# A change to a kernel

A Trainium2 kernel in raw Bass. Each change is traced through the code before it is run; then its result is given, and at the end why.

## The inputs

From the reference program:

~~~python
kernel_name = 'mk_seq_preln_d2_jaxref_r8_9247a7'
~~~

The reference program's inputs, by name, type and shape:

~~~text
L0_attn_x: float32 [16, 512, 128]
L0_attn_Wq: float32 [128, 128]
L0_attn_bq: float32 [128]
L0_attn_Wk: float32 [128, 128]
L0_attn_bk: float32 [128]
L0_attn_Wv: float32 [128, 128]
L0_attn_bv: float32 [128]
L0_attn_Wo: float32 [128, 128]
L0_attn_bo: float32 [128]
L0_ffn_rw1: float32 [128, 512]
L0_ffn_rb1: float32 [512]
L0_ffn_rw2: float32 [512, 8]
L0_ffn_rb2: float32 [8]
L0_ffn_W1: float32 [8, 128, 512]
L0_ffn_b1: float32 [8, 512]
L0_ffn_W2: float32 [8, 512, 128]
L0_ffn_b2: float32 [8, 128]
L1_attn_w_qkv: float32 [128, 3072]
L1_attn_w_out: float32 [1024, 128]
L1_attn_b_out: float32 [128]
L1_attn_logit_scale: float32 [16, 1, 1]
L1_ffn_phi_w: float32 [2048, 128]
L1_ffn_phi_b: float32 [2048]
L1_ffn_expert_w: float32 [64, 128, 128]
L1_ffn_expert_b: float32 [64, 128]
~~~

## The kernel

This version passes the check below. Parts that the changes do not touch are left out, as marked.

~~~python
import math
from contextlib import ExitStack
import concourse.bass as bass
from concourse import mybir
ALU = mybir.AluOpType
ACT = mybir.ActivationFunctionType
AX = mybir.AxisListType
F32 = mybir.dt.float32
BF16 = mybir.dt.bfloat16
F16 = mybir.dt.float16
F32R = mybir.dt.float32r
P = 128
D = 128
BATCHES = 16
SEQ = 512
TILES = SEQ // P
HEADS = 16
# ... lines 18 to 32 left out
FIRST_MAX_HEAD = 4
MAX_UNITS = [(qt, h, max(1, 4 // (qt + 1))) for qt in range(TILES) for h in range(0, HEADS, max(1, 4 // (qt + 1)))]
def order_of_work(front, back):
# ... lines 36 to 39 left out
    for h in range(HEADS):
# ... lines 41 to 45 left out
        if front and h >= FIRST_MAX_HEAD:
            done, left = h + 1 - FIRST_MAX_HEAD, HEADS - FIRST_MAX_HEAD
# ... lines 48 to 50 left out
def above_zero(eng, sem, value):
    if not isinstance(value, int) or value > 0:
        eng.wait_ge(sem, value)
# ... lines 54 to 57 left out
    def sb(self, name, shape, dt=F32):
        return self.ctx.enter_context(self.nc.sbuf_tensor(name, shape, dt))
# ... lines 60 to 68 left out
class LayerNorm:
    def __init__(self, mem, tag):
# ... lines 71 to 76 left out
        self.power = mem.sb(f"{tag}_power", [P, TILES])
# ... lines 78 to 82 left out
        self.ready = mem.sem(f"{tag}_ready")
    def set_up(self, nc, pool):
        nc.gpsimd.memset(self.power[:, :], -0.5).then_inc(self.power_ready, 1)
        nc.gpsimd.memset(self.eps[:, :], LN_EPS).then_inc(self.power_ready, 1)
        pool.wait_ge(self.power_ready, 2)
    def take_rstd(self, nc, pool, b):
        pool.wait_ge(self.mv_ready, b + 1)
        nc.gpsimd.tensor_tensor(self.var[:, :], self.mv[:, :, 1], self.eps[:, :], ALU.add).then_inc(self.var_ready, 1)
# ... lines 91 to 96 stand in the diff
        dve.wait_ge(self.stats_ready, b + 1)
        nc.vector.tensor_copy(self.carrier[:, :], self.stats[:, 0, 0:1])
# ... lines 99 to 104 stand in the diff
                                           ALU.subtract, ALU.mult)
        last.then_inc(self.ready, 1)
def stage_causal_attention(nc, X, ident, x_in, w, c):
    with ExitStack() as ctx:
        mem = Memory(nc, ctx)
        sb, ps, sem = mem.sb, mem.ps, mem.sem
# ... lines 111 to 119 left out
        xn = sb("a_xn", [P, TILES, D])
        xnT = sb("a_xnT", [D, SEQ])
        full = [sb(f"a_full_{n}", [P, SEQ]) for n in "qk"]
        rest = [sb(f"a_rest_{n}", [P, SEQ]) for n in "qk"]
        parts = [sb(f"a_parts_{n}", [P, 3, SEQ], BF16) for n in "qk"]
        heads_q = [sb(f"a_heads_q{i}", [ROWS, HEADS, SEQ], BF16) for i in range(2)]
        heads_k = [sb(f"a_heads_k{i}", [ROWS, HEADS, SEQ], BF16) for i in range(2)]
        parts_dram = nc.dram_tensor("a_parts_dram", [2, P, 3, SEQ], BF16).ap()
# ... lines 128 to 130 left out
        maxT = sb("a_maxT", [2 * HEADS, SEQ], BF16)
# ... lines 132 to 140 left out
        ln = LayerNorm(mem, "a_ln")
        x0_loaded, x_loaded, w_loaded = sem("a_x0_loaded"), sem("a_x_loaded"), sem("a_w_loaded")
        ones_ready = sem("a_ones_ready")
        xnT_made, xnT_ready = sem("a_xnT_made"), sem("a_xnT_ready")
        q_made, k_made = sem("a_q_made"), sem("a_k_made")
        made = [q_made, k_made]
# ... lines 147 to 157 left out
        v_made, v_ready = sem("a_v_made"), sem("a_v_ready")
# ... lines 159 to 170 left out
        with nc.Block() as block:
# ... lines 172 to 179 left out
            def _(sp):
                sp.dma_start(X[:, 0:TILES, :], x_view[:, 0:TILES, :]).then_inc(x0_loaded, 16)
# ... lines 182 to 187 left out
                sp.dma_start(X[:, TILES:, :], x_view[:, TILES:, :]).then_inc(x_loaded, 16)
# ... lines 189 to 208 left out
            def _(pool):
# ... lines 210 to 229 left out
            def _(dve):
# ... lines 231 to 233 left out
                def norm_group(b, j):
# ... lines 235 to 242 left out
                    nc.vector.tensor_tensor(dst, out[:, :, :, 0:HD],
                                            rsum[:, :, :].unsqueeze(3).to_broadcast([P, TILES, GROUP, HD]),
                                            ALU.mult).then_inc(heads_out_ready, 1)
                def add_to_x(b):
                    dve.wait_ge(proj_made, b + 1)
                    rows = X[:, bass.ds(TILES * b, TILES), :]
# ... lines 249 to 294 left out
            def _(act):
# ... lines 296 to 343 left out
            def _(pe):
# ... lines 345 to 348 left out
                def project(b):
                    pe.wait_ge(heads_out_ready, GROUPS * (b + 1))
                    for t in range(TILES):
                        last = nc.tensor.transpose(ps_misc[:, t * P:(t + 1) * P], heads_out[:, t, :], ident[:, :])
                    last.then_inc(outT_made, 1)
                    pe.wait_ge(outT_ready, b + 1)
                    for t in range(TILES):
                        dst = ps_misc[:, t * D:(t + 1) * D]
                        mm(dst, outT[:, t * P:(t + 1) * P], wo[:, :], start=True, stop=False)
                        last = mm(dst, ones[0:1, :], bo[:, :], start=False, stop=True)
                    last.then_inc(proj_made, 1)
# ... lines 360 to 385 left out
                def attend(bb, j):
                    seen = GROUPS * bb + j
                    pe.wait_ge(exp_a_done, HEADS * bb + (j + 1) * GROUP)
                    pe.wait_ge(exp_b_done, HEADS * bb + (j + 1) * GROUP)
                    above_zero(pe, group_out_ready, seen - 1)
                    for kt in range(TILES):
                        for g in range(GROUP):
                            h = j * GROUP + g
                            last = mm(ps_out[g * GW:(g + 1) * GW, j % 2, kt * P:SEQ], v[:, kt, h * GW:(h + 1) * GW],
                                      probs[j % 2][:, g, ST_AT[kt]:ST_AT[kt] + SEQ - kt * P],
                                      start=(kt == 0), stop=(kt == TILES - 1))
                    last.then_inc(av_done, 1)
# ... lines 398 to 462 left out
def stage_experts(nc, X, ident, w, c):
    with ExitStack() as ctx:
        mem = Memory(nc, ctx)
        sb, ps, sem = mem.sb, mem.ps, mem.sem
# ... lines 467 to 474 left out
        xn = sb("b_xn", [P, TILES, D])
        xnT = sb("b_xnT", [D, SEQ])
# ... lines 477 to 492 left out
        ln = LayerNorm(mem, "b_ln")
        w_loaded, ones_ready = sem("b_w_loaded"), sem("b_ones_ready")
        xnT_made, xnT_ready = sem("b_xnT_made"), sem("b_xnT_ready")
# ... lines 496 to 512 left out
        with nc.Block() as block:
            @block.sync
            def _(sp):
# ... lines 516 to 518 left out
            def _(pool):
# ... lines 520 to 525 left out
            def _(dve):
                def rows(b):
# ... lines 528 to 582 left out
                def add_bias(b):
                    dve.wait_ge(bias_made, b + 1)
                    dve.wait_ge(added, ADDS * b + BIAS_AFTER + 1)
                    x = X[:, bass.ds(TILES * b, TILES), :]
                    nc.vector.tensor_tensor(x, ps_rows[:, :].rearrange("p (t d) -> p t d", t=TILES), x, ALU.add)\
                        .then_inc(added, 1)
                def batch(b, last):
# ... lines 590 to 592 left out
                    for e in range(EXPERTS):
# ... lines 594 to 598 left out
                        if e == ROWS_AFTER and not last:
                            dve.wait_ge(xnT_made, b + 1)
# ... lines 601 to 608 left out
            def _(act):
# ... lines 610 to 615 left out
                def rows_to_sbuf(b):
                    act.wait_ge(xnT_made, b + 1)
                    above_zero(act, hidden_made, FF_TILES * UNITS * b)
                    nc.scalar.activation(xnT[:, :], ps_rows[:, :], ACT.Copy).then_inc(xnT_ready, 1)
                def batch(b, last):
# ... lines 621 to 624 left out
                    for u in range(2, UNITS):
                        rectify(b, u)
                        if u == BIAS_AFTER + 2:
                            act.wait_ge(gateT_made, b + 1)
                            nc.scalar.activation(gateT[:, :], ps_rows[0:EXPERTS, :], ACT.Copy).then_inc(gateT_ready, 1)
# ... lines 630 to 638 left out
            def _(pe):
                mm = nc.tensor.matmul
                def turn_rows(b):
                    pe.wait_ge(ln.ready, b + 1)
# ... lines 643 to 645 left out
                    last.then_inc(xnT_made, 1)
# ... lines 647 to 686 left out
                def batch(b, last):
                    pe.wait_ge(xnT_ready, b + 1)
# ... lines 689 to 701 left out
                with pe.Fori(1, BATCHES - 1) as b:
                    batch(b, False)
                batch(BATCHES - 1, True)
CHEADS = 16
CHD = 64
CINNER = CHEADS * CHD
PAIR_TILES = CINNER // P
NORM_FLOOR = 1e-12
MAX_SCALE = 100.0
LOG_MAX_SCALE = math.log(MAX_SCALE)
# ... lines 712 to 724 stand in the diff
        sb, ps, sem = mem.sb, mem.ps, mem.sem
        w_qk = [sb(f"c_w_qk{n}", [D, 2 * CINNER], F32R) for n in ("_high", "_low")]
        w_v = [sb(f"c_w_v{n}", [D, CINNER], F32R) for n in ("_high", "_low")]
        w_out = sb("c_w_out", [VC, CHEADS, D + 1])
        b_out = sb("c_b_out", [P, D])
        log_scale = sb("c_log_scale", [P, CHEADS])
        scale = sb("c_scale", [P, CHEADS])
# ... lines 732 to 739 stand in the diff
        inverse = [sb(f"c_inverse{i}", [P, BANK_HEADS]) for i in range(2)]
        qkT = [sb(f"c_qkT{i}_high", [P, QK_TILES, SEQ], F16) for i in range(2)]
        qkT_low = [sb(f"c_qkT{i}_low", [P, QK_TILES, SEQ], F16) for i in range(2)]
        v = [sb(f"c_v{i}", [P, TILES, CHEADS, VC]) for i in range(2)]
        probs = [sb(f"c_probs{i}", [P, TILES, SEQ]) for i in range(2)]
        w_qk_in, w_v_in = probs[0][:, :, :].rearrange("p t k -> p (t k)"), probs[1][:, 0:2, :].rearrange("p t k -> p (t k)")
        outT = [sb(f"c_outT{i}", [VC, SEQ]) for i in range(2)]
# ... lines 747 to 749 left out
        ps_front = ps("c_ps_front", [P, 512])
        ps_y = ps("c_ps_y", [P, 2, 512])
        ln = LayerNorm(mem, "c_ln")
        w_loaded, set_up = sem("c_w_loaded"), sem("c_set_up")
        w_high_ready, w_ready = sem("c_w_high_ready"), sem("c_w_ready")
        xnT_high_ready, qkT_high_ready = sem("c_xnT_high_ready"), sem("c_qkT_high_ready")
        limited, scale_ready, shifted, shift_ready = sem("c_limited"), sem("c_scale_ready"), sem("c_shifted"), sem("c_shift_ready")
        xnT_made, xnT_ready, bias_added = sem("c_xnT_made"), sem("c_xnT_ready"), sem("c_bias_added")
        tile_made, raw_ready, square_ready = sem("c_tile_made"), sem("c_raw_ready"), sem("c_square_ready")
        norm2_ready, limited_ready, inverse_ready, unit_ready, turned, qkT_ready = (
            sem("c_norm2_ready"), sem("c_limited_ready"), sem("c_inverse_ready"), sem("c_unit_ready"), sem("c_turned"), sem("c_qkT_ready"))
        v_made, v_ready = sem("c_v_made"), sem("c_v_ready")
        scores_made, exp_done = sem("c_scores_made"), sem("c_exp_done")
        out_made, outT_ready = sem("c_out_made"), sem("c_outT_ready")
        act_outT_ready = sem("c_act_outT_ready")
        y_made, rsum_ready, y_added = sem("c_y_made"), sem("c_rsum_ready"), sem("c_y_added")
        loads = [(w_qk_in, w["qkv"][:, 0:2 * CINNER]), (w_v_in, w["qkv"][:, 2 * CINNER:]),
# ... lines 767 to 780 stand in the diff
                for dst, src in loads:
                    sp.dma_start(dst, src).then_inc(w_loaded, 16)
            @block.gpsimd
            def _(pool):
                nc.gpsimd.memset(power[:, :], -0.5).then_inc(set_up, 1)
                for i in range(2):
                    nc.gpsimd.memset(v[i][:, :, :, CHD:VC], 1.0).then_inc(set_up, 1)
                ln.set_up(nc, pool)
                pool.wait_ge(set_up, 3)
                pool.wait_ge(w_loaded, 16 * len(loads))
                def normalise(b):
                    ln.take_rstd(nc, pool, b)
                    pool.wait_ge(ln.ready, b + 1)
# ... lines 794 to 848 stand in the diff
                                            AX.X, ALU.add).then_inc(norm2_ready, 1)
                    dve.wait_ge(norm2_ready, seen + 1)
                    nc.vector.tensor_scalar(norm2[i % 2][:, :], norm2[i % 2][:, :], NORM_FLOOR ** 2, UNIT ** -2, ALU.max, ALU.mult)\
# ... lines 852 to 868 stand in the diff
                    nc.vector.reciprocal(rsum[:, t % 2:t % 2 + 1], ps_y[:, t % 2, D:D + 1]).then_inc(rsum_ready, 1)
                    dve.wait_ge(rsum_ready, seen + 1)
                    x = X[:, bass.ds(TILES * b + t, 1), :].rearrange("p o d -> p (o d)")
# ... lines 872 to 880 stand in the diff
                    nc.vector.tensor_copy(part[0][:, :], whole).then_inc(w_high_ready, 1)
                    dve.wait_ge(w_high_ready, i + 1)
                    nc.vector.tensor_tensor(part[1][:, :], whole, part[0][:, :], ALU.subtract).then_inc(w_ready, 1)
                nc.vector.tensor_scalar(log_scale[:, :], log_scale[:, :], LOG_MAX_SCALE, None, ALU.min).then_inc(limited, 1)
                dve.wait_ge(scale_ready, 1)
                nc.vector.tensor_scalar(unit_scale[:, :], scale[:, :], UNIT ** -2, None, ALU.mult).then_inc(shifted, 1)
# ... lines 887 to 893 stand in the diff
                act.wait_ge(limited, 1)
                nc.scalar.activation(scale[:, :], log_scale[:, :], ACT.Exp).then_inc(scale_ready, 1)
# ... lines 896 to 898 left out
                def piece_to_sbuf(b, par, i):
                    t, g = i // QK_BANKS, i % QK_BANKS
                    act.wait_ge(turned, QK_TILES * b + i + 1)
# ... lines 902 to 919 stand in the diff
                                above_zero(act, out_made, CHEADS * bb + s - 1)
# ... lines 921 to 934 stand in the diff
                                above_zero(act, out_made, CHEADS * bb)
                            heads = CHEADS // 2
# ... lines 937 to 942 stand in the diff
                mm = nc.tensor.matmul
                pe.wait_ge(w_loaded, 16 * len(loads))
                pe.wait_ge(set_up, 3)
                pe.wait_ge(w_ready, 2)
                def in_parts(out, left, right):
                    mm(out, left[0], right[0], start=True, stop=False)
                    mm(out, left[0], right[1], start=False, stop=False)
                    return mm(out, left[1], right[0], start=False, stop=True)
                def scores(bb, par, h, half):
                    rows = slice((h % 2) * CHD, (h % 2 + 1) * CHD)
                    above_zero(pe, exp_done, 2 * (CHEADS * bb + h) + half - 1)
                    for kt in range(2 * half, 2 * half + 2):
                        k, q = ([part[par][rows, i + h // 2, :] for part in (qkT, qkT_low)] for i in (PAIR_TILES, 0))
                        last = in_parts(ps_scores[:, kt, :], [part[:, kt * P:(kt + 1) * P] for part in k], q)
                    last.then_inc(scores_made, 1)
                def attend(bb, par, h):
                    pe.wait_ge(exp_done, 2 * (CHEADS * bb + h + 1))
                    head_there(bb, h - 1)
                    for kt in range(TILES):
                        last = mm(ps_out[0:VC, :], v[par][:, kt, h, :], probs[h % 2][:, kt, :],
                                  start=(kt == 0), stop=(kt == TILES - 1))
                    last.then_inc(out_made, 1)
                def head_there(bb, h):
                    half = CHEADS // 2
                    if h < 0:
                        above_zero(pe, outT_ready, half * bb)
                    elif h % 2:
# ... lines 970 to 1044 stand in the diff
ALL_SLOTS = SEXPERTS * SLOTS
SLOT_TILES = ALL_SLOTS // P
TILE_EXPERTS = P // SLOTS
ROW_TILES = BATCHES * TILES
# ... lines 1049 to 1053 left out
def stage_slots(nc, X, ident, w, c, out):
    with ExitStack() as whole:
        mem = Memory(nc, whole)
        sb, ps, sem = mem.sb, mem.ps, mem.sem
# ... lines 1058 to 1060 left out
        xnT = sb("d_xnT", [D, ROW_TILES * P])
# ... lines 1062 to 1069 left out
        def logits(mm, ps_logits, rows, bank):
# ... lines 1071 to 1084 left out
        with ExitStack() as ctx:
            mem = Memory(nc, ctx)
            sb, ps, sem = mem.sb, mem.ps, mem.sem
            xn = sb("d_xn", [P, TILES, D])
# ... lines 1089 to 1096 left out
            power = sb("d_slot_power", [P, 2, SLOT_TILES])
# ... lines 1098 to 1103 left out
            ln = LayerNorm(mem, "d_ln")
            xnT_made, xnT_ready, xn_kept = sem("d_xnT_made"), sem("d_xnT_ready"), sem("d_xn_kept")
# ... lines 1106 to 1120 left out
            with nc.Block() as block:
                @block.sync
                def _(sp):
# ... lines 1124 to 1130 left out
                    for part in range(3):
                        sp.dma_start(bias[part:part + 1, :], bias_parts[part]).then_inc(bias_loaded, 16)
                @block.gpsimd
                def _(pool):
                    nc.gpsimd.memset(ones[:, :], 1.0).then_inc(ones_ready, 1)
                    nc.gpsimd.memset(zeros[:, :], 0.0).then_inc(zeros_ready, 1)
                    nc.gpsimd.memset(power[:, 0, :], -0.5).then_inc(ones_ready, 1)
                    nc.gpsimd.memset(power[:, 1, :], LN_EPS).then_inc(ones_ready, 1)
                    ln.set_up(nc, pool)
                    def keep(b):
                        ln.take_rstd(nc, pool, b)
                        pool.wait_ge(ln.ready, b + 1)
                        nc.gpsimd.tensor_copy(xn_all[:, bass.ds(TILES * b, TILES), :], xn[:, :, :]).then_inc(xn_kept, 1)
# ... lines 1144 to 1146 left out
                    def step(n, par):
                        for half in range(2):
                            pool.wait_ge(exp_done, 2 * n + half + 1)
                            pool.wait_ge(inverse_ready, 2 * n + half + 1)
                            e = expd[par][:, half * HALF:(half + 1) * HALF].rearrange("p (e s) -> p e s", s=SLOTS)
                            nc.gpsimd.tensor_tensor(e, e, total[:, half, :].unsqueeze(2).to_broadcast([P, SEXPERTS // 2, SLOTS]),
                                                    ALU.mult).then_inc(weights_ready, 1)
                    tiles_in_pairs(pool, step, 0)
                    pool.wait_ge(slot_mv, 1)
                    nc.gpsimd.tensor_tensor(var[:, :], mv[:, :, 1], power[:, 1, :], ALU.add).then_inc(slot_var, 1)
                    pool.wait_ge(slot_var, 1)
                    nc.gpsimd.tensor_tensor(rstd[:, :], var[:, :], power[:, 0, :], ALU.pow).then_inc(slot_rstd, 1)
                @block.vector
                def _(dve):
# ... lines 1161 to 1163 left out
                    nc.vector.tensor_tensor(bias_rest, bias_row, bias_parts[0], ALU.subtract).then_inc(bias_split, 1)
# ... lines 1165 to 1167 left out
                    nc.vector.tensor_tensor(bias_row, bias_rest, bias_parts[1], ALU.subtract).then_inc(bias_split, 1)
                    dve.wait_ge(bias_split, 4)
                    nc.vector.tensor_copy(bias_parts[2], bias_row).then_inc(bias_split, 1)
                    def normalise(b):
                        above_zero(dve, xnT_made, b)
                        above_zero(dve, xn_kept, b)
                        ln.run(nc, dve, lambda t: X[:, bass.ds(TILES * b + t, 1), :].rearrange("p o d -> p (o d)"), xn, b)
# ... lines 1175 to 1177 left out
                    def shift(n, par, half):
# ... lines 1179 to 1182 left out
                        nc.vector.tensor_reduce(peak[:, half, :], experts, AX.X, ALU.max).then_inc(peak_ready, 1)
                        dve.wait_ge(peak_ready, seen + 1)
                        above_zero(dve, mixed, n - 1)
                        nc.vector.tensor_tensor(expd[par][:, cols].rearrange("p (e s) -> p e s", s=SLOTS), experts,
                                                peak[:, half, :].unsqueeze(2).to_broadcast([P, SEXPERTS // 2, SLOTS]),
                                                ALU.subtract).then_inc(shifted, 1)
# ... lines 1189 to 1196 left out
                    def step(n, par):
                        if there(n):
                            shift(n, par, 0)
                        if there(n - 1 if isinstance(n, int) else n):
                            invert(n - 1, 1 - par, 1)
                        if there(n):
                            shift(n, par, 1)
                            invert(n, par, 0)
# ... lines 1205 to 1226 left out
                def _(act):
                    def turned(b):
# ... lines 1229 to 1237 left out
                    def step(n, par):
                        for half in range(2):
                            cols = slice(half * HALF, (half + 1) * HALF)
                            act.wait_ge(shifted, 2 * n + half + 1)
                            nc.scalar.activation(expd[par][:, cols], expd[par][:, cols], ACT.Exp).then_inc(exp_done, 1)
                            if half == 0:
                                fetch(n + 1, 1 - par)
# ... lines 1245 to 1258 left out
                def _(pe):
# ... lines 1260 to 1309 left out
        with ExitStack() as ctx:
# ... lines 1311 to 1319 left out
            total_ready, inverse_ready, weights_ready, turned, weightsT_ready, mixed, added = (
# ... lines 1321 to 1323 left out
            with nc.Block() as block:
                @block.sync
                def _(sp):
# ... lines 1327 to 1334 left out
                def _(pool):
                    def step(n, par):
                        if there(n):
                            pool.wait_ge(inverse_ready, n + 1)
                            pool.wait_ge(exp_done, n + 1)
                            above_zero(pool, turned, BANKS * (n - 1))
                            nc.gpsimd.tensor_tensor(
                                weights[par][:, :].rearrange("p (e s) -> p e s", s=SLOTS),
                                expd[par][:, :].rearrange("p (e s) -> p e s", s=SLOTS),
                                total[:, 0, :].unsqueeze(1).to_broadcast([P, SEXPERTS, SLOTS]), ALU.mult).then_inc(weights_ready, 1)
                    tiles_in_pairs(pool, step, 0)
                @block.vector
                def _(dve):
# ... lines 1348 to 1368 left out
                    def step(n, par):
                        if there(n):
                            shift(n, par)
                        if there(n - 1 if isinstance(n, int) else n):
                            invert(n - 1, 1 - par)
                        if there(n - 2 if isinstance(n, int) else n):
                            add(n - 2)
                    tiles_in_pairs(dve, step, 2)
                @block.scalar
                def _(act):
# ... lines 1379 to 1381 left out
                    def step(n, par):
                        if there(n + 1 if isinstance(n, int) else n):
                            fetch(n + 1, 1 - par)
                        if there(n - 2 if isinstance(n, int) else n):
                            for bank in range(2):
                                copy(n - 2, par, bank)
                        if there(n):
                            act.wait_ge(shifted, n + 1)
                            nc.scalar.activation(expd[par][:, :], expd[par][:, :], ACT.Exp).then_inc(exp_done, 1)
                        if there(n - 2 if isinstance(n, int) else n):
                            for bank in range(2, BANKS):
                                copy(n - 2, par, bank)
# ... lines 1394 to 1409 left out
                def _(pe):
# ... lines 1411 to 1418 left out
                    def step(n, par):
                        back = there(n - 2 if isinstance(n, int) else n)
# ... lines 1421 to 1444 left out
def build(nc, x_in, w, c, out):
    with ExitStack() as ctx:
        mem = Memory(nc, ctx)
        X = mem.sb("x_rows", [P, BATCHES * TILES, D])
        ident = mem.sb("ident", [P, P])
# ... lines 1450 to 1469 left out
    after = np.triu(np.ones((P, P)), 1)
# ... lines 1471 to 1474 left out
    rows = []
    for _ in range(3):
# ... lines 1477 to 1516 left out
~~~

## The check

Each version is built for the chip and then run in the instruction-level simulator with its race detector on. The run must end, and the outputs must be finite and agree with the reference within bounds. A version can fail by a data race, a semaphore race, a deadlock, NaN or inf, wrong values, a read of memory that it has not written, or a refusal by the build. The simulator fills memory that was never written with NaN and refuses most reads of bytes that still belong to an earlier tile.

## Change 1, to the kernel above

~~~diff
--- before.py
+++ after.py
@@ -91,6 +91,9 @@
         pool.wait_ge(self.var_ready, b + 1)
         nc.gpsimd.tensor_tensor(self.rstd[:, :], self.var[:, :], self.power[:, :], ALU.pow).then_inc(self.rstd_ready, 1)
     def run(self, nc, dve, rows, out, b):
+        self.take_statistics(nc, dve, rows, b)
+        self.normalise(nc, dve, rows, out, b)
+    def take_statistics(self, nc, dve, rows, b):
         for t in range(TILES):
             last = nc.vector.bn_stats(self.stats[:, t, :], rows(t))
         last.then_inc(self.stats_ready, 1)
@@ -99,6 +102,7 @@
         for t in range(TILES):
             last = nc.vector.bn_aggr(self.mv[:, t, :], self.stats[:, t, :])
         last.then_inc(self.mv_ready, 1)
+    def normalise(self, nc, dve, rows, out, b):
         dve.wait_ge(self.rstd_ready, b + 1)
         for t in range(TILES):
             last = nc.vector.tensor_scalar(out[:, t, :], rows(t), self.mv[:, t, 0:1], self.rstd[:, t:t + 1],
@@ -712,13 +716,17 @@
 EXP_ROOM = 75.0
 BANK_HEADS = 512 // CHD
 BANK_PAIRS = 512 // P
+RAWS = 4
 QK_TILES = 2 * PAIR_TILES
 QK_BANKS = 2 * CINNER // 512
 V_BANKS = TILES * CINNER // 512
 VC = CHD + 1
-STEPS = CHEADS + 2
+STEPS = CHEADS
+LEAD = 2
 UNIT = 256.0
-NORMALISE_STEP = 8
+STATISTICS_STEP = 7
+NORMALISE_STEP = 9
+TURN_STEP = STEPS - LEAD - 1
 def stage_cosine_attention(nc, X, ident, w, c):
     with ExitStack() as ctx:
         mem = Memory(nc, ctx)
@@ -732,8 +740,8 @@
         unit_scale = sb("c_unit_scale", [P, CHEADS])
         shift = sb("c_shift", [P, CHEADS])
         xn = sb("c_xn", [P, TILES, D])
-        xnT = [sb(f"c_xnT{n}", [D, SEQ], F32R) for n in ("_high", "_low")]
-        raw = [sb(f"c_raw{i}", [P, SEQ]) for i in range(3)]
+        xnT = [[sb(f"c_xnT{i}{n}", [D, SEQ], F32R) for n in ("_high", "_low")] for i in range(2)]
+        raw = [sb(f"c_raw{i}", [P, SEQ]) for i in range(RAWS)]
         square = [sb(f"c_square{i}", [P, SEQ]) for i in range(2)]
         norm2 = [sb(f"c_norm2{i}", [P, BANK_HEADS]) for i in range(2)]
         power = sb("c_power", [P, BANK_HEADS])
@@ -767,14 +775,22 @@
                  (w_out[:, :, :], w["out"]), (b_out[:, :], w["b_out"].partition_broadcast(P)),
                  (log_scale[:, :], w["log_scale"].partition_broadcast(P))]
         def pipeline(eng, step):
-            step(0, None, 0, True)
-            step(1, 0, 1, True)
+            step(0, None, None, None, 1)
+            step(1, 0, None, None, 0)
+            step(2, 1, 0, None, 1)
             with eng.Fori(0, (BATCHES - 4) // 2) as i:
-                step(2 * i + 2, 2 * i + 1, 0, True)
-                step(2 * i + 3, 2 * i + 2, 1, True)
-            step(BATCHES - 2, BATCHES - 3, 0, True)
-            step(BATCHES - 1, BATCHES - 2, 1, False)
-            step(None, BATCHES - 1, 0, False)
+                step(2 * i + 3, 2 * i + 2, 2 * i + 1, 2 * i, 0)
+                step(2 * i + 4, 2 * i + 3, 2 * i + 2, 2 * i + 1, 1)
+            step(BATCHES - 1, BATCHES - 2, BATCHES - 3, BATCHES - 4, 0)
+            step(None, BATCHES - 1, BATCHES - 2, BATCHES - 3, 1)
+            step(None, None, BATCHES - 1, BATCHES - 2, 0)
+            step(None, None, None, BATCHES - 1, 1)
+        def piece(after, front, i):
+            b, i = (front, i) if i < QK_TILES else (after, i - QK_TILES)
+            return None if b is None else (b, i, QK_TILES * b + i)
+        def head(back, old, h):
+            b, h = (back, h) if h >= 0 else (old, h + CHEADS)
+            return None if b is None else (b, h, CHEADS * b + h)
         with nc.Block() as block:
             @block.sync
             def _(sp):
@@ -794,55 +810,55 @@
                     x = X[:, bass.ds(TILES * b, TILES), :]
                     nc.gpsimd.tensor_tensor(x, x, b_out[:, :].unsqueeze(1).to_broadcast([P, TILES, D]), ALU.add)\
                         .then_inc(bias_added, 1)
-                normalise(0)
-                def step(b, bb, par, more):
-                    if b is None:
-                        return
-                    for s in range(QK_TILES + 1):
-                        if more and s == NORMALISE_STEP:
-                            normalise(b + 1)
-                        if s < QK_TILES:
-                            seen = QK_TILES * b + s
+                def step(after, b, bb, old, par):
+                    for s in range(STEPS):
+                        if after is not None and s == STATISTICS_STEP:
+                            normalise(after)
+                        made, summed = piece(after, b, s + LEAD), piece(after, b, s + 1)
+                        if made:
+                            _, i, seen = made
                             pool.wait_ge(raw_ready, seen + 1)
                             above_zero(pool, norm2_ready, seen - 1)
-                            nc.gpsimd.tensor_tensor(square[s % 2][:, :], raw[s % 3][:, :],
-                                                    raw[s % 3][:, :], ALU.mult).then_inc(square_ready, 1)
-                        if s > 0:
-                            seen = QK_TILES * b + s - 1
+                            nc.gpsimd.tensor_tensor(square[i % 2][:, :], raw[i % RAWS][:, :],
+                                                    raw[i % RAWS][:, :], ALU.mult).then_inc(square_ready, 1)
+                        if summed:
+                            _, i, seen = summed
                             pool.wait_ge(limited_ready, seen + 1)
                             above_zero(pool, unit_ready, seen - 1)
-                            nc.gpsimd.tensor_tensor(inverse[(s - 1) % 2][:, :], norm2[(s - 1) % 2][:, :], power[:, :], ALU.pow)\
+                            nc.gpsimd.tensor_tensor(inverse[i % 2][:, :], norm2[i % 2][:, :], power[:, :], ALU.pow)\
                                 .then_inc(inverse_ready, 1)
                 pipeline(pool, step)
             @block.vector
             def _(dve):
-                def normalise(b):
-                    above_zero(dve, xnT_made, b)
-                    ln.run(nc, dve, lambda t: X[:, bass.ds(TILES * b + t, 1), :].rearrange("p o d -> p (o d)"), xn, b)
-                def step(b, bb, par, more):
-                    if b is not None:
-                        dve.wait_ge(xnT_high_ready, b + 1)
-                        nc.vector.tensor_tensor(xnT[1][:, :], ps_front[:, :], xnT[0][:, :], ALU.subtract)\
-                            .then_inc(xnT_ready, 1)
+                def rows_of(b):
+                    return lambda t: X[:, bass.ds(TILES * b + t, 1), :].rearrange("p o d -> p (o d)")
+                def step(after, b, bb, old, par):
                     for s in range(STEPS):
-                        if b is not None and s >= 2:
-                            unit_length(b, s - 2)
-                        if bb is not None and s >= 2:
-                            add_head(bb, s - 2, 0)
-                            add_head(bb, s - 2, 1)
-                        if b is not None and s >= 2:
-                            piece_to_sbuf(b, bb, par, s - 2)
-                        if bb is not None and s >= 2:
-                            add_head(bb, s - 2, 2)
-                            add_head(bb, s - 2, 3)
-                        if bb is not None and s % 2 == 0 and 1 <= s <= CHEADS:
-                            head_to_sbuf(bb, s - 1)
-                        if b is not None and 1 <= s <= QK_TILES:
-                            square_sum(b, s - 1)
-                        if more and s == NORMALISE_STEP:
-                            normalise(b + 1)
-                def square_sum(b, i):
-                    seen = QK_TILES * b + i
+                        done, summed = head(bb, old, s - 2), piece(after, b, s + 1)
+                        if b is not None:
+                            unit_length(b, s)
+                        if done:
+                            add_head(*done, 0)
+                            add_head(*done, 1)
+                        if b is not None:
+                            piece_to_sbuf(b, par, s)
+                        if done:
+                            add_head(*done, 2)
+                            add_head(*done, 3)
+                        if s % 2 == 0 and head(bb, old, s - 1):
+                            head_to_sbuf(*head(bb, old, s - 1))
+                        if after is not None and s == STATISTICS_STEP:
+                            ln.take_statistics(nc, dve, rows_of(after), after)
+                        if after is not None and s == NORMALISE_STEP:
+                            above_zero(dve, xnT_made, after)
+                            ln.normalise(nc, dve, rows_of(after), xn, after)
+                        if after is not None and s == TURN_STEP:
+                            low, high = xnT[1 - par][1], xnT[1 - par][0]
+                            dve.wait_ge(xnT_high_ready, after + 1)
+                            nc.vector.tensor_tensor(low[:, :], ps_front[:, :], high[:, :], ALU.subtract).then_inc(xnT_ready, 1)
+                        if summed:
+                            square_sum(*summed)
+                def square_sum(b, i, seen):
                     dve.wait_ge(square_ready, seen + 1)
                     above_zero(dve, inverse_ready, seen - 1)
                     nc.vector.tensor_reduce(norm2[i % 2][:, :], square[i % 2][:, :].rearrange("p (h d) -> p h d", d=CHD),
@@ -852,17 +868,17 @@
                         .then_inc(limited_ready, 1)
                 def unit_length(b, i):
                     dve.wait_ge(inverse_ready, QK_TILES * b + i + 1)
-                    rows = raw[i % 3][:, :].rearrange("p (h d) -> p h d", d=CHD)
+                    rows = raw[i % RAWS][:, :].rearrange("p (h d) -> p h d", d=CHD)
                     nc.vector.tensor_tensor(rows, rows, inverse[i % 2][:, :].unsqueeze(2).to_broadcast([P, BANK_HEADS, CHD]),
                                             ALU.mult).then_inc(unit_ready, 1)
-                def piece_to_sbuf(b, bb, par, i):
+                def piece_to_sbuf(b, par, i):
                     t, g = i // QK_BANKS, i % QK_BANKS
                     place = (slice(None), slice(g * BANK_PAIRS, (g + 1) * BANK_PAIRS), slice(t * P, (t + 1) * P))
                     dve.wait_ge(qkT_high_ready, QK_TILES * b + i + 1)
                     nc.vector.tensor_tensor(qkT_low[par][place], ps_front[:, :].rearrange("p (j t) -> p j t", j=BANK_PAIRS),
                                             qkT[par][place], ALU.subtract).then_inc(qkT_ready, 1)
-                def add_head(b, h, t):
-                    seen = TILES * (CHEADS * b + h) + t
+                def add_head(b, h, number, t):
+                    seen = TILES * number + t
                     if h == 0 and t == 0:
                         dve.wait_ge(bias_added, b + 1)
                     dve.wait_ge(y_made, seen + 1)
@@ -872,9 +888,9 @@
                     above_zero(dve, y_added, seen - TILES + 1)
                     nc.vector.scalar_tensor_tensor(x, ps_y[:, t % 2, 0:D], rsum[:, t % 2:t % 2 + 1], x, ALU.mult, ALU.add)\
                         .then_inc(y_added, 1)
-                def head_to_sbuf(b, h):
-                    dve.wait_ge(out_made, CHEADS * b + h + 1)
-                    above_zero(dve, y_made, TILES * (CHEADS * b + h - 1))
+                def head_to_sbuf(b, h, number):
+                    dve.wait_ge(out_made, number + 1)
+                    above_zero(dve, y_made, TILES * (number - 1))
                     nc.vector.tensor_copy(outT[h % 2][:, :], ps_out[0:VC, :]).then_inc(outT_ready, 1)
                 dve.wait_ge(w_loaded, 16 * len(loads))
                 for i, (part, whole) in enumerate(((w_qk, w_qk_in), (w_v, w_v_in))):
@@ -887,7 +903,6 @@
                 nc.vector.tensor_scalar(shift[:, :], scale[:, :], -1.0, EXP_ROOM, ALU.mult, ALU.add).then_inc(shifted, 1)
                 dve.wait_ge(shifted, 2)
                 nc.vector.tensor_scalar(shift[:, :], shift[:, :], 0.0, None, ALU.min).then_inc(shift_ready, 1)
-                normalise(0)
                 pipeline(dve, step)
             @block.scalar
             def _(act):
@@ -902,18 +917,15 @@
                     nc.scalar.activation(qkT[par][:, g * BANK_PAIRS:(g + 1) * BANK_PAIRS, t * P:(t + 1) * P],
                                          ps_front[:, :].rearrange("p (j t) -> p j t", j=BANK_PAIRS), ACT.Copy)\
                         .then_inc(qkT_high_ready, 1)
-                def step(b, bb, par, more):
+                def step(after, b, bb, old, par):
                     for s in range(STEPS):
-                        if b is not None and s == 0:
-                            act.wait_ge(xnT_made, b + 1)
-                            above_zero(act, v_made, V_BANKS * b)
-                            nc.scalar.activation(xnT[0][:, :], ps_front[:, :], ACT.Copy).then_inc(xnT_high_ready, 1)
-                        if b is not None and s < QK_TILES:
-                            seen = QK_TILES * b + s
+                        made = piece(after, b, s + LEAD)
+                        if made:
+                            _, i, seen = made
                             act.wait_ge(tile_made, seen + 1)
-                            above_zero(act, turned, seen - 2 if s > 2 else QK_TILES * b)
-                            nc.scalar.activation(raw[s % 3][:, :], ps_front[:, :], ACT.Copy).then_inc(raw_ready, 1)
-                        if bb is not None and s < CHEADS:
+                            above_zero(act, turned, seen - RAWS + 1)
+                            nc.scalar.activation(raw[i % RAWS][:, :], ps_front[:, :], ACT.Copy).then_inc(raw_ready, 1)
+                        if bb is not None:
                             for half in range(2):
                                 seen = 2 * (CHEADS * bb + s) + half
                                 act.wait_ge(scores_made, seen + 1)
@@ -921,14 +933,14 @@
                                 nc.scalar.activation(probs[s % 2][:, 2 * half:2 * half + 2, :],
                                                      ps_scores[:, 2 * half:2 * half + 2, :], ACT.Exp,
                                                      bias=shift[:, s:s + 1], scale=unit_scale[:, s:s + 1]).then_inc(exp_done, 1)
-                        if b is not None and s >= 2:
-                            piece_to_sbuf(b, par, s - 2)
-                        if bb is not None and s % 2 == 1 and s <= CHEADS:
+                        if b is not None:
+                            piece_to_sbuf(b, par, s)
+                        if bb is not None and s % 2 == 1:
                             seen = CHEADS * bb + s - 1
                             act.wait_ge(out_made, seen + 1)
                             above_zero(act, y_made, TILES * (seen - 1))
                             nc.scalar.activation(outT[(s - 1) % 2][:, :], ps_out[0:VC, :], ACT.Copy).then_inc(act_outT_ready, 1)
-                        if b is not None and s % 2 == 1 and s < QK_TILES:
+                        if b is not None and s % 2 == 1:
                             n = s // 2
                             act.wait_ge(v_made, V_BANKS * b + n + 1)
                             if bb is not None:
@@ -937,6 +949,9 @@
                             nc.scalar.activation(v[par][:, n // 2, (n % 2) * heads:(n % 2 + 1) * heads, 0:CHD],
                                                  ps_front[:, :].rearrange("p (h d) -> p h d", d=CHD), ACT.Copy)\
                                 .then_inc(v_ready, 1)
+                        if after is not None and s == TURN_STEP:
+                            act.wait_ge(xnT_made, after + 1)
+                            nc.scalar.activation(xnT[1 - par][0][:, :], ps_front[:, :], ACT.Copy).then_inc(xnT_high_ready, 1)
                 pipeline(act, step)
             @block.tensor
             def _(pe):
@@ -970,75 +985,77 @@
                         pe.wait_ge(outT_ready, half * bb + h // 2 + 1)
                     else:
                         pe.wait_ge(act_outT_ready, half * bb + h // 2 + 1)
-                def project(bb, h, t):
-                    seen = TILES * (CHEADS * bb + h) + t
+                def project(bb, h, number, t):
+                    seen = TILES * number + t
                     if t == 0:
                         head_there(bb, h)
                     above_zero(pe, y_added, seen - 1)
                     mm(ps_y[:, t % 2, 0:D + 1], outT[h % 2][:, t * P:(t + 1) * P], w_out[:, h, :], start=True, stop=True)\
                         .then_inc(y_made, 1)
-                def front_free(b, s):
-                    if s > 0:
-                        pe.wait_ge(raw_ready, QK_TILES * b + s)
-                    if s > 2:
-                        pe.wait_ge(qkT_ready, QK_TILES * b + s - 2)
-                    if s > 1:
+                def make_piece(after, b, par, s):
+                    owner, i, _ = piece(after, b, s + LEAD)
+                    source = xnT[par] if owner is b else xnT[1 - par]
+                    if s == 0:
+                        pe.wait_ge(raw_ready, QK_TILES * b + LEAD)
+                        above_zero(pe, v_ready, V_BANKS * b)
+                    elif s == TURN_STEP + 1:
+                        pe.wait_ge(xnT_ready, after + 1)
+                    elif b is None:
+                        pe.wait_ge(raw_ready, QK_TILES * after + i)
+                    elif s % 2 == 0:
                         pe.wait_ge(v_ready, V_BANKS * b + s // 2)
-                def step(b, bb, par, more):
+                    else:
+                        pe.wait_ge(qkT_ready, QK_TILES * b + s)
+                    t, g = i // QK_BANKS, i % QK_BANKS
+                    in_parts(ps_front[:, :], [part[:, t * P:(t + 1) * P] for part in source],
+                             [part[:, g * 512:(g + 1) * 512] for part in w_qk]).then_inc(tile_made, 1)
+                def turn_piece(after, b, s):
+                    pe.wait_ge(unit_ready, QK_TILES * b + s + 1)
+                    if piece(after, b, s + LEAD):
+                        pe.wait_ge(raw_ready, QK_TILES * b + s + LEAD + 1)
+                    elif s % 2 == 0:
+                        pe.wait_ge(v_ready, V_BANKS * b + s // 2)
+                    else:
+                        pe.wait_ge(qkT_ready, QK_TILES * b + s)
+                    for j in range(BANK_PAIRS):
+                        last = nc.tensor.transpose(ps_front[:, j * P:(j + 1) * P], raw[s % RAWS][:, j * P:(j + 1) * P], ident[:, :])
+                    last.then_inc(turned, 1)
+                def step(after, b, bb, old, par):
                     for s in range(STEPS):
-                        attended = bb is not None and s < CHEADS
-                        projected = bb is not None and s >= 2
-                        if b is not None and s == 0:
-                            pe.wait_ge(ln.ready, b + 1)
-                            above_zero(pe, v_ready, V_BANKS * b)
-                            above_zero(pe, qkT_ready, QK_TILES * b)
+                        projected, attended = head(bb, old, s - 2), head(bb, old, s - 1)
+                        if piece(after, b, s + LEAD):
+                            make_piece(after, b, par, s)
+                        if bb is not None and s == 0:
+                            pe.wait_ge(qkT_ready, QK_TILES * (bb + 1))
+                            pe.wait_ge(v_ready, V_BANKS * (bb + 1))
+                        if bb is not None:
+                            scores(bb, 1 - par, s, 0)
+                        if projected:
+                            project(*projected, 0)
+                        if bb is not None:
+                            scores(bb, 1 - par, s, 1)
+                        if projected:
+                            project(*projected, 1)
+                        if b is not None:
+                            turn_piece(after, b, s)
+                        if projected:
+                            project(*projected, 2)
+                        if attended:
+                            attend(attended[0], 1 - par if s > 0 else par, attended[1])
+                        if projected:
+                            project(*projected, 3)
+                        if b is not None and s % 2 == 1:
+                            n = s // 2
+                            pe.wait_ge(qkT_ready, QK_TILES * b + s + 1)
+                            in_parts(ps_front[:, :], [part[:, (n // 2) * P:(n // 2 + 1) * P] for part in xnT[par]],
+                                     [part[:, (n % 2) * 512:(n % 2 + 1) * 512] for part in w_v]).then_inc(v_made, 1)
+                        if after is not None and s == TURN_STEP:
+                            pe.wait_ge(ln.ready, after + 1)
+                            if b is not None:
+                                pe.wait_ge(v_ready, V_BANKS * b + s // 2 + 1)
                             for t in range(TILES):
                                 last = nc.tensor.transpose(ps_front[:, t * P:(t + 1) * P], xn[:, t, :], ident[:, :])
                             last.then_inc(xnT_made, 1)
-                        if attended and s == 0:
-                            pe.wait_ge(qkT_ready, QK_TILES * (bb + 1))
-                            pe.wait_ge(v_ready, V_BANKS * (bb + 1))
-                            scores(bb, 1 - par, s, 0)
-                        if b is not None and s == 0:
-                            pe.wait_ge(xnT_ready, b + 1)
-                        if b is not None and s < QK_TILES:
-                            front_free(b, s)
-                            t, g = s // QK_BANKS, s % QK_BANKS
-                            in_parts(ps_front[:, :], [part[:, t * P:(t + 1) * P] for part in xnT],
-                                     [part[:, g * 512:(g + 1) * 512] for part in w_qk]).then_inc(tile_made, 1)
-                        if attended and s > 0:
-                            scores(bb, 1 - par, s, 0)
-                        if projected:
-                            project(bb, s - 2, 0)
-                        if attended:
-                            scores(bb, 1 - par, s, 1)
-                        if projected:
-                            project(bb, s - 2, 1)
-                        if b is not None and s >= 2:
-                            pe.wait_ge(unit_ready, QK_TILES * b + s - 1)
-                            pe.wait_ge(raw_ready, QK_TILES * b + min(s + 1, QK_TILES))
-                            if s == QK_TILES:
-                                pe.wait_ge(v_ready, V_BANKS * (b + 1))
-                            if s > QK_TILES:
-                                pe.wait_ge(qkT_ready, QK_TILES * b + s - 2)
-                            for j in range(BANK_PAIRS):
-                                last = nc.tensor.transpose(ps_front[:, j * P:(j + 1) * P],
-                                                           raw[(s - 2) % 3][:, j * P:(j + 1) * P], ident[:, :])
-                            last.then_inc(turned, 1)
-                        if projected:
-                            project(bb, s - 2, 2)
-                        if bb is not None and 1 <= s <= CHEADS:
-                            attend(bb, 1 - par, s - 1)
-                        if projected:
-                            project(bb, s - 2, 3)
-                        if b is not None and s % 2 == 1 and s < QK_TILES:
-                            n = s // 2
-                            if s > 1:
-                                pe.wait_ge(qkT_ready, QK_TILES * b + s - 1)
-                            else:
-                                pe.wait_ge(raw_ready, QK_TILES * b + s + 1)
-                            in_parts(ps_front[:, :], [part[:, (n // 2) * P:(n // 2 + 1) * P] for part in xnT],
-                                     [part[:, (n % 2) * 512:(n % 2 + 1) * 512] for part in w_v]).then_inc(v_made, 1)
                 pipeline(pe, step)
 SEXPERTS = 64
 SLOTS = 32
~~~

### Trace

1. The hunks, in the diff's order.
 - `LayerNorm.run` is split into `take_statistics` (stats, `mv_ready`) and `normalise` (waits `rstd_ready`, writes `out`, increments `ready`).
 - Constants: `RAWS = 4`, `STEPS = 16`, `LEAD = 2`, `STATISTICS_STEP = 7`, `NORMALISE_STEP = 9`, `TURN_STEP = 13`.
 - `xnT` becomes two pairs and `raw` four buffers.
 - `pipeline` passes `(after, b, bb, old, par)`; `piece` and `head` are new helpers.
 - Pool: `normalise(after)` at s = 7, then the square of piece s+2, then the power of piece s+1.
 - DVE: `unit_length(b, s)`, heads s-2, statistics at 7, normalise at 9, xnT low at 13, `square_sum` of piece s+1.
 - ACT: raw of piece s+2, exp, qkT high, outT, v, xnT high at 13.
 - PE: `make_piece`, scores, projections, `turn_piece`, attend, V, turn of xn, all with new waits on `ps_front`.

2. Space. Growth is 4096 B (`xnT`) plus 2048 B (`raw`) per partition. Sum in bytes: X 32768, ident 512, w_qk 16384, w_v 8192, w_out 16·129·4 = 8256, b_out 512, four [P,16] 256, xn 2048, xnT 8192, raw 8192, square 4096, norm2/power/inverse 160, qkT 32768, qkT_low 32768, v 33280, probs 16384, outT 4096. Total 208864. The Trainium skill's SBUF page gives about 208 KiB usable. That leaves about 4,000 B for the LayerNorm buffers (stats near 96 B, the others tens of bytes) and `rsum`. Some lines that may allocate are left out; nothing printed exceeds the limit.

3. Pipeline indices. The calls are (0,–,–,–,1), (1,0,–,–,0), (2,1,0,–,1). The loop's i = 0..5 covers after = 3..14, and the tail covers 15 and the drain. Batch 0 is turned into `xnT[1 - par]` = `xnT[0]`, and the next step reads `xnT[par]` = `xnT[0]`. In the last two calls `b` is None and no piece is made. `owner is b` compares the very object passed, so symbolic batches also select the right pair. These indices agree.

4. Does `ps_front` get overwritten early? At s = 0 `make_piece` waits raw 16b+2 and v 8b, covering the last V of the previous step. At s = 2 it waits v 8b+1, which is n = 0 from s = 1. At odd s it waits qkT 16b+s, the preceding turn. At s = 14 it waits `xnT_ready`, which DVE gives after ACT's copy. `turn_piece` waits raw 16b+s+3, the piece just made. V waits qkT 16b+s+1. The turn of xn at 13 waits v 8b+7, which is n = 6. Each previous reader is covered.

5. `raw` reuse: ACT waits `turned` ≥ seen-3, so piece seen-4 has been transposed; `seen % 4` equals `i % 4` because 16 divides by 4. Closed. For v, `out_made` ≥ 16·bb covers `old`'s head 15, attended at s = 0 with `v[par]`; V first comes at s = 1. Closed too.

6. Now the order between Pool and DVE around the split norm. Pool's `normalise(b)` still reads `ln.take_rstd(nc, pool, b)` followed by `pool.wait_ge(ln.ready, b + 1)`, then the bias add. It stands at the top of s = 7, before that step's square and power. `ln.ready` now comes only from DVE's `ln.normalise`, at s = 9. Can DVE reach s = 9 while Pool sits at s = 7?

7. First call, after = 0, b = None. At s = 7 DVE takes the statistics; Pool makes rstd and waits `ln.ready` ≥ 1. DVE has no `unit_length` and no `square_sum` until s = 15, so it reaches s = 9, passes `rstd_ready` ≥ 1 and increments `ready`. Pool goes on: squares of pieces 0 and 1 at s = 14, 15, and the power of piece 0 at s = 15. `inverse_ready` = 1, `square_ready` = 2. No stall here.

8. Second call, after = 1, b = 0. For s = 0..6 Pool makes squares 2..8 and powers 1..7, so `square_ready` can reach 9 and `inverse_ready` 8. At s = 7 Pool takes rstd once `mv_ready` ≥ 2, then waits `ln.ready` ≥ 2. The square of piece 9 and the power of piece 8 are queued behind that wait.

9. DVE in the same call. At s = 7, `unit_length(0, 7)` waits `inverse_ready` ≥ 8: met. The statistics give `mv_ready` = 2. `square_sum` of piece 8 waits `square_ready` ≥ 9: met, and `limited_ready` reaches 9. At s = 8 the first line is `unit_length(0, 8)`, with `dve.wait_ge(inverse_ready, QK_TILES * b + i + 1)` = 9. The value stays at 8: the ninth increment is Pool's power of piece 8, which is behind `ln.ready` ≥ 2. That increment is DVE's at s = 9, behind this very wait.

10. Could another instruction break the circle? `inverse_ready` is incremented only by Pool's pow, and `ln.ready` only at the end of `normalise`. Each engine passes its own waits in program order. The old code did the whole `run` at DVE's s = 8, whose own preceding waits needed no Pool output queued behind its wait, so the circle did not exist there; the split placed two more `unit_length` waits (pieces 8 and 9) between statistics and normalise. ACT and PE then starve as well: `unit_ready` stops at 8, so `turn_piece` of s = 8 waits for ever.

11. Weighing. The space sum fits as far as printed, and the PSUM and buffer handovers traced are ordered. The Pool–DVE circle in the second call is independent of timing: Pool at s = 7 needs `ln.ready` 2, DVE at s = 8 needs `inverse_ready` 9. The expected outcome is a deadlock in the cosine attention stage while batch 0 is at the front.

Verdict before the run: it deadlocks (chance of passing: 3 in 100).

### Result

The version deadlocked.

~~~text
DeadlockException: Deadlock detected!
simulate(): machine quiescent with 9 timeline(s) still parked — deadlock:
  Core 0: DVE waits for PL, PL waits for DVE.
  The program has branches, so an instruction said to be still to come may never run.
  Core 0: DVE is stuck at I-6435 (TensorTensor, kernel.py:872): c_inverse_ready (Sem124) is 8 and must be >= 9. PL I-5662 (TensorTensor, kernel.py:828) would add 1, but comes 4 instructions after I-5656, where PL is stuck; 87 more instructions would add to it.
  Core 0: PL is stuck at I-5656 (TensorTensor, kernel.py:811): c_ln_ready (Sem105) is 1 and must be >= 2. DVE I-6452 (TensorScalarPtr, kernel.py:108) would add 1, but comes 11 instructions after I-6435, where DVE is stuck; 4 more instructions would add to it.
  Core 0: ACT is stuck at I-10238 (Activation, kernel.py:917): c_turned (Sem126) is 8 and must be >= 9. PE I-12035 (Matmult, kernel.py:1021) would add 1, but comes 4 instructions after I-12031, where PE is stuck; 87 more instructions would add to it.
  Core 0: SP is stuck at I-16491 (EventSemaphore, just after kernel.py:798): barrier_Pool_Activation_PE_DVE_SP_release (Sem97) is 0 and must be >= 1. PL I-16494 (EventSemaphore, just before kernel.py:67) would add 4, but comes 407 instructions after I-5656, where PL is stuck; 6 more instructions 
~~~

## Trying a fix

Steps 8 to 10 found this circle: Pool is stuck with c_ln_ready 1, needing 2; DVE with c_inverse_ready 8, needing 9. Pool must make rstd at STATISTICS_STEP, but wait on ln.ready and add the bias only at NORMALISE_STEP, with powers 8 and 9 already issued.

~~~diff
--- before.py
+++ after.py
@@ -805,6 +805,5 @@
                 pool.wait_ge(set_up, 3)
                 pool.wait_ge(w_loaded, 16 * len(loads))
-                def normalise(b):
-                    ln.take_rstd(nc, pool, b)
+                def add_bias(b):
                     pool.wait_ge(ln.ready, b + 1)
                     x = X[:, bass.ds(TILES * b, TILES), :]
@@ -814,5 +813,7 @@
                     for s in range(STEPS):
                         if after is not None and s == STATISTICS_STEP:
-                            normalise(after)
+                            ln.take_rstd(nc, pool, after)
+                        if after is not None and s == NORMALISE_STEP:
+                            add_bias(after)
                         made, summed = piece(after, b, s + LEAD), piece(after, b, s + 1)
                         if made:
~~~

Before Pool waits at s = 9 it has issued squares through piece 10 and powers through piece 9. DVE needs no more to reach `ln.normalise`, so the circle opens. The bias add still follows `ln.ready`, and the next `take_rstd` still follows that wait. No semaphore count or buffer changes. The remaining risk is a later fault in the steady loop or the drain, which the first run never reached; the handovers printed there appear ordered. Chance of passing: 88 in 100.

The patched version passed the check.

The run confirms that moving Pool's `ln.ready` wait to `NORMALISE_STEP` cures the circle and that no second fault stops the steady loop or the drain; the patched version was not run on a chip. The split of the norm stays whole. At s = 9 Pool's square of piece 11 and power of piece 10 stand behind that wait, and DVE needs neither before `ln.normalise`.

## Why change 1 failed

The rule, from the code and message: a wait placed ahead of work that its signaller needs before it can signal never clears. In the earlier passing kernel, for each batch after the first, both statistics and normalise ran at DVE's s = 8, and every Pool output DVE needed up to there, rstd included, stood ahead of Pool's `ln.ready` wait.

The same semaphore waits in the same program order would hang a chip too (not run).

The trace in hindsight. The trace's verdict was right, and steps 8 and 9 decided it. The PE line of step 1 says too much: only `make_piece`, `turn_piece`, V and the turn of xn have new waits for `ps_front`; scores, projections and attend do not touch `ps_front`, and their waits are unchanged. Step 2 recounts to 208864 B, leaving about 4,000 B, though the LayerNorm sizes there rested on left-out lines; the build got through, which settles that doubt. The `ps_front` and `raw` handovers of steps 4 and 5 were not tested by the failing run beyond the stall, but the patched version keeps those lines and passed.

To carry over. When a fused step is split across pipeline stages on one engine, check on the partner engine that its blocking wait does not stand ahead of outputs the first engine needs before it gives the signal; count those semaphores for the first call with both roles active.
